# A change to a kernel

A Trainium2 kernel in Tile for eight cores. Each change is traced through the code before it is run; then its result is given, and at the end why.

## The inputs

From the reference program:

~~~python
kernel_name = 'mk_sandwich_d2_jaxref_r8_e1bb50'
~~~

The reference program's inputs, by name, type and shape, before any split over the cores:

~~~text
L0_attn_data: bfloat16 [2, 1024, 128]
L0_attn_W_qkv: bfloat16 [128, 3072]
L0_attn_b_qkv: bfloat16 [3072]
L0_attn_W_out: bfloat16 [1024, 128]
L0_attn_b_out: bfloat16 [128]
L0_ffn_enc_W: bfloat16 [128, 256]
L0_ffn_enc_b: bfloat16 [256]
L0_ffn_s2c_W: bfloat16 [256, 64]
L0_ffn_s2c_b: bfloat16 [64]
L0_ffn_rW1: bfloat16 [64, 64]
L0_ffn_rb1: bfloat16 [64]
L0_ffn_rW2: bfloat16 [64, 8]
L0_ffn_rb2: bfloat16 [8]
L0_ffn_We1: bfloat16 [8, 64, 128]
L0_ffn_be1: bfloat16 [8, 128]
L0_ffn_We2: bfloat16 [8, 128, 64]
L0_ffn_be2: bfloat16 [8, 64]
L0_ffn_c2s_W: bfloat16 [64, 256]
L0_ffn_c2s_b: bfloat16 [256]
L0_ffn_dec_W: bfloat16 [256, 128]
L0_ffn_dec_b: bfloat16 [128]
L0_ffn_ln_g: bfloat16 [128]
L0_ffn_ln_b: bfloat16 [128]
L1_attn_w_qkv: bfloat16 [384, 128]
L1_attn_b_qkv: bfloat16 [384]
L1_attn_w_o: bfloat16 [128, 128]
L1_attn_b_o: bfloat16 [128]
L1_ffn_Wr: bfloat16 [128, 8]
L1_ffn_W1: bfloat16 [8, 128, 512]
L1_ffn_b1: bfloat16 [8, 512]
L1_ffn_W2: bfloat16 [8, 512, 128]
L1_ffn_b2: bfloat16 [8, 128]
~~~

## The kernel

This version passes the check below. Lines that stand in the diff are not repeated here, as marked.

~~~python
import numpy as np
import ml_dtypes
import concourse.bass as bass
import concourse.tile as tile
from concourse import mybir
F32 = mybir.dt.float32
BF = mybir.dt.bfloat16
HF = mybir.dt.float16
I32 = mybir.dt.int32
U32 = mybir.dt.uint32
AF = mybir.ActivationFunctionType
ALU = mybir.AluOpType
AX = mybir.AxisListType
PSUM = bass.MemoryType.PSUM
def input_shard_spec():
    return {"L0_attn_data": ("core_a", None, None), "L0_attn_W_out": (("core_b", "hbm"), None)}
def kernel(tc, ins, outs):
# ... lines 18 to 34 stand in the diff
        tc.tile_pool(name="sm", bufs=4) as sm,
    ):
        def row1(ap):
# ... lines 38 to 47 stand in the diff
            in_=ins["L0_attn_W_qkv"][:, :].rearrange("d (s c) -> d s c", s=3)[:, :, bass.ds(qi * 256, 256)],
        )
        bqv = wp.tile([1, 3, 256], BF, name="bqv")
        nc.scalar.dma_start(
# ... lines 52 to 62 stand in the diff
        nc.gpsimd.memset(zrow[:], 0.0)
        bvc = wp.tile([2, 128], BF, name="bvc")
        nc.sync.dma_start(
            out=bvc[:],
            in_=ins["L0_attn_b_qkv"][2048:3072].rearrange("(n w) -> n w", w=128)[bass.ds(qi * 2, 2), :],
# ... lines 68 to 84 stand in the diff
            nonlocal o
            ro[key] = (o, n)
            nc.sync.dma_start(out=rows[0:1, o:o + n], in_=ap)
            o += n
        def R(key, i=0, w=None):
            a, n = ro[key]
            w = n if w is None else w
            return rows[0:1, a + i * w:a + i * w + w]
        addrow("b_out", row1(ins["L0_attn_b_out"][:]), 128)
        addrow("enc_b", row1(ins["L0_ffn_enc_b"][:]), 256)
        addrow("s2c_b", row1(ins["L0_ffn_s2c_b"][:]), 64)
        addrow("be2", ins["L0_ffn_be2"][:, :].rearrange("(a e) m -> a (e m)", a=1), 512)
        addrow("c2s_b", row1(ins["L0_ffn_c2s_b"][:]), 256)
# ... lines 98 to 119 stand in the diff
            nc.gpsimd.memset(send[:], 0.0)
            q = nc.sync
            q.dma_start(out=encw[:], in_=ins["L0_ffn_enc_W"][:, :])
            q.dma_start(out=s2cw[:], in_=ins["L0_ffn_s2c_W"][:, :].rearrange("(j p) d -> p j d", p=128))
            q.dma_start(out=rw1[0:64, :], in_=ins["L0_ffn_rW1"][:, :])
            q.dma_start(out=rw1[64:65, :], in_=row1(ins["L0_ffn_rb1"][:]))
            q.dma_start(out=rw2[0:64, :], in_=ins["L0_ffn_rW2"][:, :])
            q.dma_start(out=rw2[64:65, :], in_=row1(ins["L0_ffn_rb2"][:]))
# ... lines 128 to 146 stand in the diff
        def moments(src, n, tag):
            st = sm.tile([128, n, 6], F32, name="st_" + tag)
            mv = sm.tile([128, n, 2], F32, name="mv_" + tag)
            for b in range(n):
                nc.vector.bn_stats(st[:, b, :], src(b))
            for b in range(n):
                nc.vector.bn_aggr(mv[:, b, :], st[:, b, :])
            return mv
        def rsqrt(var, n, tag):
            rs = sm.tile([128, n], F32, name="rs_" + tag)
            v = sm.tile([128, n], F32, name="v_" + tag)
            nc.vector.tensor_scalar(v[:], var, 1e-5, None, ALU.add)
            nc.gpsimd.tensor_tensor(rs[:], v[:], mhalf[:, 0:n], ALU.pow)
            return rs
        def stats(src, n, tag):
            mv = moments(src, n, tag)
# ... lines 163 to 168 stand in the diff
            tc.tile_pool(name="psP", bufs=2, space=PSUM) as psP,
            tc.tile_pool(name="psY", bufs=1, space=PSUM) as psY,
            tc.tile_pool(name="pp", bufs=3) as pp,
        ):
            xnT = wp.tile([128, 1024], HF, name="xnT")
            for g in range(2):
                mv, rs = stats(lambda b: xk[:, g * 4 + b, :], 4, "a%d" % g)
                xn = wp.tile([128, 4, 128], HF, name="xn%d" % g)
                nmr = sm.tile([128, 4], F32, name="nmr%d" % g)
                nc.vector.scalar_tensor_tensor(nmr[:], mv[:, :, 0], -1.0, rs[:], ALU.mult, ALU.mult)
                tp = psP.tile([128, 512], HF, name="tp", tag="p")
                for b in range(4):
                    if b % 2:
                        nc.scalar.activation(xn[:, b, :], xk[:, g * 4 + b, :], AF.Identity, bias=nmr[:, b:b + 1], scale=rs[:, b:b + 1])
                    else:
                        norm(xn[:, b, :], xk[:, g * 4 + b, :], mv, rs, b)
                for b in range(4):
                    nc.tensor.transpose(tp[:, b * 128:(b + 1) * 128], xn[:, b, :], ident[:])
                nc.vector.tensor_copy(xnT[:, g * 512:(g + 1) * 512], tp[:])
            qT = wp.tile([128, 4, 2, 256], HF, name="qT")
            kT = wp.tile([128, 2, 1024], HF, name="kT")
            def chunk(c):
                return (qi + (1 + c)) % 4 if c < 3 else qi
            def proj_q(c):
                q_ps = psP.tile([128, 2, 256], F32, name="q_ps", tag="p")
                xq = xnT[:, bass.ds(chunk(c) * 256, 256)]
# ... lines 195 to 200 stand in the diff
                nc.tensor.matmul(k_ps[:], wqkv[:, 1, j * 128:(j + 1) * 128], xnT[:, g * 512:(g + 1) * 512])
                if eng == 0:
                    nc.scalar.copy(kT[:, j, g * 512:(g + 1) * 512], k_ps[:])
                else:
                    nc.vector.tensor_copy(kT[:, j, g * 512:(g + 1) * 512], k_ps[:])
            def proj_v(k2):
                v_ps = psP.tile([128, 2, 4, 64], F32, name="v_ps", tag="p")
                for k in range(2):
                    kb = k2 * 2 + k
                    nc.tensor.matmul(v_ps[:, k, :, :], xnT[:, kb * 128:(kb + 1) * 128], wqkv[:, 2, :])
                nc.vector.tensor_copy(vA[:, k2 * 2:k2 * 2 + 2, :, 0:64], v_ps[:])
            S, P, O, Y, ON, OT = {}, {}, {}, {}, {}, {}
            def emit_S(g):
                u, cc = divmod(g, 4)
                c, j = divmod(u, 2)
                t = S[g] = psS.tile([128, 2, 2, 256], F32, name="S")
                for k in range(2):
                    kb = cc * 2 + k
                    for h in range(2):
                        nc.tensor.matmul(
                            t[:, h, k, :],
                            kT[h * 64:(h + 1) * 64, j, kb * 128:(kb + 1) * 128],
                            qT[h * 64:(h + 1) * 64, c, j, :],
                        )
            def emit_exp(g):
                u, cc = divmod(g, 4)
                if cc == 0:
                    P[u] = pp.tile([128, 2, 8, 256], BF, name="P")
                nc.scalar.activation(P[u][:, :, cc * 2:cc * 2 + 2, :], S.pop(g)[:], AF.Exp, scale=0.125)
            def emit_AV(g):
                u, cc = divmod(g, 4)
                c, j = divmod(u, 2)
                if cc == 0:
                    O[u] = psO.tile([128, 4, 65], F32, name="ops")
                    nc.tensor.matmul(O[u][:], ones[0:1, 0:128], zrow[0:1, 0:260], start=True, stop=False, skip_group_check=True)
                for k in range(2):
                    kb = cc * 2 + k
                    for h in range(2):
                        for qb in range(2):
                            nc.tensor.matmul(
                                O[u][:, qb * 2 + h, :],
                                P[u][:, h, kb, qb * 128:(qb + 1) * 128],
                                vA[:, kb, j * 2 + h, :],
                                start=False, stop=(kb == 7), skip_group_check=True,
                            )
            def post1(u):
                ops = O.pop(u)
                ri = sm.tile([128, 4], F32, name="ri")
                nc.vector.reciprocal(ri[:], ops[:, :, 64])
                on = ON[u] = wk.tile([128, 4, 64], HF, name="on")
                nc.vector.tensor_tensor(on[:], ops[:, :, 0:64], ri[:].unsqueeze(2).to_broadcast([128, 4, 64]), ALU.mult)
            def post2(u):
                on = ON.pop(u)
                tp = psP.tile([128, 256], HF, name="otp", tag="p")
                for qb in range(2):
                    nc.tensor.transpose(tp[:, qb * 128:(qb + 1) * 128], on[:, qb * 2:qb * 2 + 2, :].rearrange("p a b -> p (a b)"), ident[:])
                oT = OT[u] = wk.tile([128, 256], HF, name="oT")
                nc.vector.tensor_copy(oT[:], tp[:])
            def post3(u):
                c, j = divmod(u, 2)
                oT = OT.pop(u)
                for qb in range(2):
                    nc.tensor.matmul(
                        Y[c][:, qb, :], oT[:, qb * 128:(qb + 1) * 128], wout[:, j, :],
                        start=False, stop=(j == 1), skip_group_check=True,
                    )
                if j == 1 and c < 3:
                    nc.vector.tensor_copy(
                        send[:, bass.ds(grp * 4 + chunk(c), 1), :].rearrange("p a f -> p (a f)"),
                        Y[c][:].rearrange("p a b -> p (a b)"),
                    )
            yrow = wp.tile([1, 2, 256], HF, name="yrow")
            def bias_row():
                tb = psP.tile([128, 2], BF, name="tbv", tag="p")
                nc.tensor.transpose(tb[:], bvc[:], identb[0:2, 0:2])
                bvT = wp.tile([128, 2], BF, name="bvT")
                nc.vector.tensor_copy(bvT[:], tb[:])
                yc = psP.tile([1, 2, 128], F32, name="yc", tag="p")
                for rep in range(2):
                    for j in range(2):
                        nc.tensor.matmul(yc[:, rep, :], bvT[:, j:j + 1], wout[:, j, :], start=(j == 0), stop=(j == 1))
                nc.vector.tensor_copy(yrow[:, 0, :], yc[:].rearrange("a b c -> a (b c)"))
                nc.vector.tensor_tensor(yrow[:, 1, :], yc[:].rearrange("a b c -> a (b c)"), yrow[:, 0, :], ALU.subtract)
            def begin_y(c):
                yps = Y[c] = psY.tile([128, 2, 128], F32, name="yps")
                yf = yps[:].rearrange("p a b -> p (a b)")
                for i in range(2):
                    nc.tensor.matmul(yf, ones[0:1, 0:128], yrow[0:1, i, :], start=(i == 0), stop=False, skip_group_check=True)
                if c == 3:
                    for b in range(2):
                        nc.tensor.matmul(yps[:, b, :], ones[0:1, 0:128], R("b_out"), start=False, stop=False, skip_group_check=True)
            def add_recv():
                yf = Y[3][:].rearrange("p a b -> p (a b)")
                for s in range(4):
                    nc.tensor.matmul(
                        yf, ident[:], recv[:, bass.ds(grp * 4 + s, 1), :].rearrange("p a f -> p (a f)"),
                        start=False, stop=False, skip_group_check=True,
                    )
            def exchange():
                with tc.collective(replica_groups=[list(range(8))], shared_outs=[recv[:]], sems=1) as cc:
                    (rsem,) = cc.sems
                    cc.remote_dma_broadcast_einops(recv[:], send[:], remote_sem=rsem, rearrange="R p S f -> S p R f")
                    cc.wait_inc(rsem, 16, acquire=[recv[:]])
            w1T = wp.tile([128, 3, 128], BF, name="w1T")
            woT = wp.tile([128, 128], F32, name="woT")
            wop = wp.tile([128, 128], BF, name="wop")
            def prep_l1():
                tw = psP.tile([128, 3, 128], BF, name="tw", tag="p")
                for s in range(3):
                    nc.tensor.transpose(tw[:, s, :], wqkv1[:, s, :], identb)
                nc.vector.tensor_copy(w1T[:], tw[:])
                nc.gpsimd.tensor_copy(wop[:].rearrange("d (j h) -> d h j", h=8), wo1[:].rearrange("d (h j) -> d h j", h=8))
                two = psP.tile([128, 128], BF, name="two", tag="p")
# ... lines 314 to 356 stand in the diff
                    nc.vector.tensor_scalar(yc[:, b, :], y[:, b, :], mv[:, b, 0:1], None, ALU.subtract)
                xx = wp.tile([128, 2, 128], F32, name="x_" + tag)
                for b in range(2):
                    nc.vector.scalar_tensor_tensor(xx[:, b, :], yc[:, b, :], rs[:, b:b + 1], base[:, b, :], ALU.mult, ALU.add)
                mv, rs = stats(lambda b: xx[:, b, :], 2, tag + "2")
# ... lines 362 to 370 stand in the diff
            tp = ps.tile([128, 256], HF, name="tp_" + tag, tag="a")
            nT = wk.tile([128, 256], HF, name="nT_" + tag)
            for b in range(2):
                nc.tensor.transpose(tp[:, b * 128:(b + 1) * 128], n[:, b, :], ident[:])
            nc.vector.tensor_copy(nT[:], tp[:])
            return nT
        def gates(lg, dt, tag):
            mx = sm.tile([128, 2, 8], F32, name="mx_" + tag)
            ix = sm.tile([128, 2, 8], U32, name="ix_" + tag)
            for b in range(2):
                nc.vector.max(mx[:, b, :], lg[:, b, :])
            d = sm.tile([128, 2], F32, name="d_" + tag)
            nc.vector.tensor_tensor(d[:], mx[:, :, 0], mx[:, :, 1], ALU.subtract)
            t = sm.tile([128, 2], F32, name="t_" + tag)
            nc.scalar.activation(t[:], d[:], AF.Tanh, scale=0.5)
            for b in range(2):
                nc.vector.max_index(ix[:, b, :], mx[:, b, :], lg[:, b, :])
            e = sm.tile([128, 2, 2, 8], F32, name="e_" + tag)
            io = iota[:].unsqueeze(1).to_broadcast([128, 2, 8])
            for i in range(2):
                nc.vector.tensor_tensor(e[:, i, :, :], io, ix[:, :, i:i + 1].to_broadcast([128, 2, 8]), ALU.is_equal)
            a = sm.tile([128, 2, 2, 8], F32, name="ab_" + tag)
            nc.vector.tensor_tensor(a[:, 0, :, :], e[:, 0, :, :], e[:, 1, :, :], ALU.add)
            nc.vector.tensor_tensor(a[:, 1, :, :], e[:, 0, :, :], e[:, 1, :, :], ALU.subtract)
            h = sm.tile([128, 2, 2, 8], F32, name="hab_" + tag)
            nc.vector.tensor_scalar(h[:], a[:], 0.5, None, ALU.mult)
            g = sm.tile([128, 2, 8], dt, name="g_" + tag)
            for b in range(2):
                nc.vector.scalar_tensor_tensor(g[:, b, :], h[:, 1, b, :], t[:, b:b + 1], h[:, 0, b, :], ALU.mult, ALU.add)
            return g
        on1 = ones[0:1, 0:128]
        with (
            tc.tile_pool(name="psA", bufs=2, space=PSUM) as psA,
            tc.tile_pool(name="psB", bufs=2, space=PSUM) as psB,
            tc.tile_pool(name="psH", bufs=4, space=PSUM) as psH,
        ):
            ct = wk.tile([65, 256], HF, name="ct")
            nc.gpsimd.memset(ct[64:65, :], 1.0)
            rt = wk.tile([65, 256], HF, name="rt")
            nc.gpsimd.memset(rt[64:65, :], 1.0)
            enc = [psB.tile([128, 256], F32, name="enc%d" % i, tag="b") for i in range(2)]
            for i in range(2):
                nc.tensor.matmul(enc[i][:], R("enc_b", i, 128), ones[0:1, :], start=True, stop=False)
            n2T = transposed(psA, n2, "c")
            sp = [wk.tile([128, 256], HF, name="sp%d" % i) for i in range(2)]
            ct_ps = psA.tile([64, 256], F32, name="ct_ps", tag="a")
            nc.tensor.matmul(ct_ps[:], R("s2c_b"), ones[0:1, :], start=True, stop=False)
            for i in range(2):
                nc.tensor.matmul(enc[i][:], encw[:, i * 128:(i + 1) * 128], n2T[:], start=False, stop=True)
                nc.scalar.activation(sp[i][:], enc[i][:], AF.Sigmoid)
            for i in range(2):
                nc.tensor.matmul(ct_ps[:], s2cw[:, i, :], sp[i][:], start=False, stop=(i == 1))
            nc.vector.tensor_copy(ct[0:64, :], ct_ps[:])
            r_ps = psB.tile([64, 256], F32, name="r_ps", tag="b")
            nc.tensor.matmul(r_ps[:], rw1[:], ct[:])
# ... lines 426 to 448 stand in the diff
                nc.tensor.matmul(eo[:], on1, R("be2"), start=True, stop=False, skip_group_check=True)
                eos.append(eo)
            egs = []
            for b in range(2):
                eo = eos[b]
                for e in range(8):
                    nc.tensor.matmul(eo[:, e, :], hT[:, e, b * 128:(b + 1) * 128], we2[:, e, :], start=False, stop=True, skip_group_check=True)
# ... lines 456 to 468 stand in the diff
            for b in range(2):
                nc.tensor.matmul(de_ps[:, b, :], on1, R("dec_b"), start=(b == 0), stop=False, skip_group_check=True)
            for i in range(2):
                nc.tensor.matmul(smp[i][:], c2sw[:, i * 128:(i + 1) * 128], of[:], start=False, stop=True)
                nc.scalar.activation(sp2[i][:], smp[i][:], AF.Sigmoid)
            for i in range(2):
                for b in range(2):
# ... lines 476 to 482 stand in the diff
            for b in range(2):
                nc.vector.scalar_tensor_tensor(w[:, b, :], de[:, b, :], mv[:, b, 0:1], lng[:, 0, :], ALU.subtract, ALU.mult)
            for b in range(2):
                nc.vector.scalar_tensor_tensor(z[:, b, :], w[:, b, :], rs[:, b:b + 1], lng[:, 1, :], ALU.mult, ALU.add)
            x2, n3, _, _ = mid(z, x1, "b")
            kvp = [psB.tile([128, 256], F32, name="kv%d" % b, tag="b") for b in range(2)]
            for b in range(2):
                nc.tensor.matmul(kvp[b][:], on1, R("b1qkv")[:, 128:384], start=True, stop=False)
            q_ps = psH.tile([128, 256], F32, name="q1_ps", tag="h")
            nc.tensor.matmul(q_ps[:], R("b1qkv")[:, 0:128], ones[0:1, :], start=True, stop=False)
            y1_ps = psH.tile([128, 2, 128], F32, name="y1_ps", tag="h")
            for b in range(2):
                nc.tensor.matmul(y1_ps[:, b, :], on1, R("b_o"), start=(b == 0), stop=False, skip_group_check=True)
            n3T = transposed(psA, n3, "f")
            kv = [wk.tile([128, 256], HF, name="kvs%d" % b) for b in range(2)]
            for b in range(2):
                nc.tensor.matmul(kvp[b][:], n3T[:, b * 128:(b + 1) * 128], w1T[:, 1:3, :].rearrange("p a b -> p (a b)"), start=False, stop=True)
            nc.scalar.copy(kv[0][:], kvp[0][:])
            nc.vector.tensor_copy(kv[1][:], kvp[1][:])
            nc.tensor.matmul(q_ps[:], w1T[:, 0, :], n3T[:], start=False, stop=True)
            q1 = wk.tile([128, 256], HF, name="q1")
            KV_ps = psA.tile([128, 128], F32, name="KV_ps", tag="a")
            for b in range(2):
# ... lines 506 to 582 stand in the diff
                nc.vector.tensor_scalar(ac[:, b, :], acc[:, b, :], mv[:, b, 0:1], None, ALU.subtract)
            x4 = wp.tile([128, 2, 128], BF, name="x4")
            for b in range(2):
                nc.vector.scalar_tensor_tensor(x4[:, b, :], ac[:, b, :], rs[:, b:b + 1], x3[:, b, :], ALU.mult, ALU.add)
            xa = wp.tile([128, 8, 256], BF, name="xa")
            with tc.collective(replica_groups=[list(range(8))], shared_outs=[xa[:]], sems=1) as cc:
                (fsem,) = cc.sems
                cc.remote_dma_broadcast_einops(xa[:], x4[:].rearrange("p b d -> p (b d)"), remote_sem=fsem, repeat="R p f -> S p R f")
                cc.wait_inc(fsem, 16, acquire=[xa[:]])
            for n, eng in ((0, nc.sync), (1, nc.scalar)):
                eng.dma_start(
# ... lines 594 to 596 stand in the diff
~~~

## The check

Each version is built for the chip and then run in the instruction-level simulator with its race detector on. The run must end, and the outputs must be finite and agree with the reference within bounds. A version can fail by a data race, a semaphore race, a deadlock, NaN or inf, wrong values, a read of memory that it has not written, or a refusal by the build. The simulator fills memory that was never written with NaN and refuses most reads of bytes that still belong to an earlier tile. Tile gives a tile its slot at its first write; tiles of one tag take their slots in the order in which the code first writes them, while other ready work may be reordered; a deadlock over slots is found when the kernel is built.

## Change 1, to the kernel above

~~~diff
--- before.py
+++ after.py
@@ -18,17 +18,10 @@
     nc = tc.nc
     out = outs[0]
     x = ins["L0_attn_data"]
-    pid = nc.partition_id()
-    grp = pid // 4
-    qi = pid % 4
     eye = np.eye(128, dtype=np.float32)
     hm = (np.arange(128)[:, None] % 8 == np.arange(128)[None, :] % 8).astype(np.float32)
-    ind = np.zeros((128, 512), np.float32)
-    for a in (0, 64):
-        ind[a, 0:256] = 1.0
-        ind[a + 1, 256:512] = 1.0
     c_ident = nc.inline_tensor(eye.astype(np.float16), name="own_ident")
-    c_misc = nc.inline_tensor(np.concatenate([eye, hm, ind], axis=1).astype(ml_dtypes.bfloat16), name="own_misc")
+    c_misc = nc.inline_tensor(np.concatenate([eye, hm], axis=1).astype(ml_dtypes.bfloat16), name="own_misc")
     with (
         tc.tile_pool(name="wp", bufs=1) as wp,
         tc.tile_pool(name="wk", bufs=2) as wk,
@@ -38,10 +31,13 @@
             return ap.rearrange("(a n) -> a n", a=1)
         xk = wp.tile([128, 8, 128], BF, name="xk")
         xs = x[0].rearrange("(p b) d -> p b d", p=128)
-        for hh in range(2):
-            nc.sync.dma_start(out=xk[:, hh * 4:hh * 4 + 4, :], in_=xs[:, hh * 4:hh * 4 + 4, :])
+        for hh, eng in ((0, nc.sync), (1, nc.scalar)):
+            eng.dma_start(out=xk[:, hh * 4:hh * 4 + 4, :], in_=xs[:, hh * 4:hh * 4 + 4, :])
         ident = wp.tile([128, 128], HF, name="ident")
         nc.sync.dma_start(out=ident[:], in_=c_ident[:, :])
+        pid = nc.partition_id()
+        grp = pid // 4
+        qi = pid % 4
         wqkv = wp.tile([128, 3, 256], BF, name="wqkv")
         nc.scalar.dma_start(
             out=wqkv[:],
@@ -52,11 +48,12 @@
             out=bqv[:],
             in_=row1(ins["L0_attn_b_qkv"][:]).rearrange("a (s c) -> a s c", s=3)[:, :, bass.ds(qi * 256, 256)],
         )
-        nc.scalar.preload_act_table(AF.Exp)
+        dum = wp.tile([1, 4], F32, name="dum")
         ones = wp.tile([1, 256], BF, name="ones")
         nc.gpsimd.memset(ones[:], 1.0)
         vA = wp.tile([128, 8, 4, 65], HF, name="vA")
         nc.gpsimd.memset(vA[:, :, :, 64:65], 1.0)
+        nc.scalar.activation(dum[0:1, 0:1], ones[0:1, 0:1], AF.Exp)
         mhalf = wp.tile([128, 4], F32, name="mhalf")
         nc.gpsimd.memset(mhalf[:], -0.5)
         zrow = wp.tile([1, 260], BF, name="zrow")
@@ -68,17 +65,16 @@
         )
         wout = wp.tile([128, 2, 128], BF, name="wout")
         nc.sync.dma_start(out=wout[:], in_=ins["L0_attn_W_out"][:, :].rearrange("(j p) d -> p j d", p=128))
-        misc = wp.tile([128, 768], BF, name="misc")
+        misc = wp.tile([128, 256], BF, name="misc")
         nc.sync.dma_start(out=misc[:], in_=c_misc[:, :])
         identb = misc[:, 0:128]
         hmask = misc[:, 128:256]
-        ind = misc[:, 256:768]
         xo = wp.tile([128, 2, 128], BF, name="xo")
         nc.sync.dma_start(
             out=xo[:],
             in_=x[0].rearrange("(p q b) d -> p q b d", p=128, q=4)[:, bass.ds(qi, 1), :, :],
         )
-        rows = wp.tile([1, 4096], BF, name="rows")
+        rows = wp.tile([1, 2048], BF, name="rows")
         ro = {}
         o = 0
         def addrow(key, ap, n):
@@ -98,22 +94,24 @@
         addrow("dec_b", row1(ins["L0_ffn_dec_b"][:]), 128)
         addrow("b1qkv", row1(ins["L1_attn_b_qkv"][:]), 384)
         addrow("b_o", row1(ins["L1_attn_b_o"][:]), 128)
-        addrow("b2", ins["L1_ffn_b2"][:, :].rearrange("(a e) d -> a (e d)", a=1), 1024)
+        b2 = wp.tile([8, 128], BF, name="b2")
+        nc.sync.dma_start(out=b2[:], in_=ins["L1_ffn_b2"][:, :])
         encw = wp.tile([128, 256], BF, name="encw")
         s2cw = wp.tile([128, 2, 64], BF, name="s2cw")
         rw1 = wp.tile([65, 64], BF, name="rw1")
         rw2 = wp.tile([65, 8], BF, name="rw2")
         we1 = wp.tile([65, 8, 128], BF, name="we1")
         we2 = wp.tile([128, 8, 64], BF, name="we2")
-        c2sw = wp.tile([64, 256], BF, name="c2sw")
+        c2sw = wp.tile([128, 256], BF, name="c2sw")
         decw = wp.tile([128, 2, 128], BF, name="decw")
         lng = wp.tile([128, 2, 128], BF, name="lng")
         wqkv1 = wp.tile([128, 3, 128], BF, name="wqkv1")
         wo1 = wp.tile([128, 128], BF, name="wo1")
         wr = wp.tile([128, 8], BF, name="wr")
-        w1 = wp.tile([128, 8, 512], BF, name="w1")
+        w1 = wp.tile([128, 8, 512], HF, name="w1")
+        w1a = wp.tile([128, 8, 512], BF, name="w1a")
+        w1b = wp.tile([128, 8, 512], BF, name="w1b")
         w2 = wp.tile([128, 8, 4, 128], BF, name="w2")
-        b1r = wp.tile([128, 8, 128], BF, name="b1r")
         send = wp.tile([128, 8, 256], HF, name="send")
         recv = wp.tile([128, 8, 256], HF, name="recv")
         def late_loads():
@@ -128,19 +126,21 @@
             q.dma_start(out=we1[0:64, :, :], in_=ins["L0_ffn_We1"][:, :, :].rearrange("e m h -> m e h"))
             q.dma_start(out=we1[64:65, :, :].rearrange("a e h -> a (e h)"), in_=ins["L0_ffn_be1"][:, :].rearrange("(a e) h -> a (e h)", a=1))
             q.dma_start(out=we2[:], in_=ins["L0_ffn_We2"][:, :, :].rearrange("e h m -> h e m"))
-            q.dma_start(out=c2sw[:], in_=ins["L0_ffn_c2s_W"][:, :])
+            for a in range(2):
+                q.dma_start(out=c2sw[a * 64:(a + 1) * 64, :], in_=ins["L0_ffn_c2s_W"][:, :])
             q.dma_start(out=decw[:], in_=ins["L0_ffn_dec_W"][:, :].rearrange("(j p) d -> p j d", p=128))
             for i, k in enumerate(("L0_ffn_ln_g", "L0_ffn_ln_b")):
                 q.dma_start(out=lng[:, i, :], in_=row1(ins[k][:]).to_broadcast([128, 128]))
             q.dma_start(out=wqkv1[:], in_=ins["L1_attn_w_qkv"][:, :].rearrange("(j p) d -> p j d", p=128))
             q.dma_start(out=wo1[:], in_=ins["L1_attn_w_o"][:, :])
             q.dma_start(out=wr[:], in_=ins["L1_ffn_Wr"][:, :])
-            for a in range(2):
-                q.dma_start(
-                    out=b1r[a * 64:a * 64 + 2, :, :],
-                    in_=ins["L1_ffn_b1"][:, a * 256:(a + 1) * 256].rearrange("e (n w) -> n e w", n=2),
-                )
-            q.dma_start(out=w1[:], in_=ins["L1_ffn_W1"][:, :, :].rearrange("e d h -> d e h"))
+            W1 = ins["L1_ffn_W1"]
+            q.dma_start(out=w1a[1:128, :, :], in_=W1[:, 1:128, :].rearrange("e d h -> d e h"))
+            q.dma_start(out=w1a[0:1, :, :].rearrange("a e h -> a (e h)"), in_=ins["L1_ffn_b1"][:, :].rearrange("(a e) h -> a (e h)", a=1))
+            nc.gpsimd.memset(w1b[0:1, :, :], 0.0)
+            q.dma_start(out=w1b[1:128, :, :], in_=W1[:, 0:1, :].rearrange("e a h -> a e h").to_broadcast([127, 8, 512]))
+            for e in range(8):
+                nc.gpsimd.tensor_tensor(w1[:, e, :], w1a[:, e, :], w1b[:, e, :], ALU.subtract)
             q.dma_start(out=w2[:], in_=ins["L1_ffn_W2"][:, :, :].rearrange("e (n p) d -> p e n d", p=128))
         iota = wp.tile([128, 8], U32, name="iota")
         nc.gpsimd.iota(iota[:], [[1, 8]], base=0, channel_multiplier=0)
@@ -163,6 +163,9 @@
             return mv, rsqrt(mv[:, :, 1], n, tag)
         def norm(dst, src, mv, rs, b):
             nc.vector.tensor_scalar(dst, src, mv[:, b, 0:1], rs[:, b:b + 1], ALU.subtract, ALU.mult)
+        ET = mybir.EngineType
+        order = tc.manual_schedule(engines={ET.PE, ET.Activation, ET.DVE})
+        order.__enter__()
         with (
             tc.tile_pool(name="psS", bufs=2, space=PSUM) as psS,
             tc.tile_pool(name="psO", bufs=1, space=PSUM) as psO,
@@ -195,6 +198,10 @@
                 for j in range(2):
                     nc.tensor.matmul(q_ps[:, j, :], bqv[0:1, 0, j * 128:(j + 1) * 128], ones[0:1, :], start=True, stop=False)
                     nc.tensor.matmul(q_ps[:, j, :], wqkv[:, 0, j * 128:(j + 1) * 128], xq, start=False, stop=True)
+                    if c == 0 and j == 0:
+                        nc.vector.tensor_copy(qT[:, 0, 0, :], q_ps[:, 0, :])
+                if c == 0:
+                    return q_ps
                 nc.vector.tensor_copy(qT[:, c, :, :], q_ps[:])
             def proj_k(j, g, eng):
                 k_ps = psP.tile([128, 512], F32, name="k_ps", tag="p")
@@ -314,43 +321,51 @@
                 nc.tensor.transpose(two[:], wop[:], identb)
                 nc.vector.tensor_copy(woT[:], two[:])
             fill = {g: [] for g in range(40)}
+            early = {g: [] for g in range(40)}
             proj_k(0, 0, 0)
-            proj_q(0)
+            q0 = proj_q(0)
             proj_k(0, 1, 1)
             emit_S(0)
             emit_S(1)
-            fill[0] += [lambda: proj_k(1, 0, 1), lambda: proj_k(1, 1, 1), lambda: proj_v(0), late_loads]
-            fill[1] += [lambda: proj_v(1)]
-            fill[2] += [lambda: proj_v(2)]
-            fill[3] += [lambda: proj_v(3)]
-            fill[4] += [bias_row, lambda: begin_y(0)]
-            fill[5] += [lambda: proj_q(1)]
+            nc.vector.tensor_copy(qT[:, 0, 1, :], q0[:, 1, :])
+            fill[0] += [lambda: proj_k(1, 0, 1), lambda: proj_k(1, 1, 1), late_loads]
+            fill[1] += [lambda: proj_v(0), lambda: proj_v(1)]
+            fill[2] += [lambda: proj_v(2), lambda: proj_v(3)]
+            fill[5] += [bias_row, lambda: begin_y(0)]
+            fill[4] += [lambda: proj_q(1)]
             fill[9] += [lambda: proj_q(2)]
             fill[13] += [lambda: proj_q(3)]
-            fill[18] += [prep_l1]
+            fill[22] += [prep_l1]
             for c in range(1, 4):
                 fill[8 * c + 4] += [lambda c=c: begin_y(c)]
             for u in range(7):
-                fill[4 * u + 5] += [lambda u=u: post1(u)]
-                fill[4 * u + 6] += [lambda u=u: post2(u)]
-                fill[4 * u + 7] += [lambda u=u: post3(u)]
+                d = 2 if u == 0 else 0
+                early[4 * u + 5 + d] += [lambda u=u: post1(u)]
+                fill[4 * u + 6 + d] += [lambda u=u: post2(u)]
+                fill[4 * u + 7 + d] += [lambda u=u: post3(u)]
             fill[24 + 3] += [exchange]
+            av = {0: 3, 1: 4, 2: 5, 3: 6, 4: 7, 5: 7, 6: 8, 7: 8}
             for g in range(32):
                 emit_exp(g)
+                todo = [a for a in range(31) if av.get(a, a + 1) == g]
+                for f in early[g]:
+                    f()
+                for a in todo:
+                    emit_AV(a)
+                for f in fill[g]:
+                    f()
                 if g + 2 < 32:
                     emit_S(g + 2)
-                if g >= 1:
-                    emit_AV(g - 1)
-                for f in fill[g]:
-                    f()
-            nc.scalar.preload_act_table(AF.Sigmoid)
-            add_recv()
+            nc.scalar.activation(dum[0:1, 1:2], P[7][0:1, 0, 7, 0:1], AF.Sigmoid)
             emit_AV(31)
             post1(7)
+            add_recv()
             post2(7)
             post3(7)
             yps = Y[3]
-            def mid(y, base, tag, keep=None):
+            n4 = wp.tile([128, 2, 128], HF, name="n4")
+            nc.gpsimd.memset(n4[:, :, 0:1], 1.0)
+            def mid(y, base, tag, n=None):
                 mv, rs = stats(lambda b: y[:, b, :], 2, tag + "1")
                 yc = wk.tile([128, 2, 128], F32, name="yc_" + tag)
                 for b in range(2):
@@ -362,9 +377,11 @@
                 xc = wk.tile([128, 2, 128], F32, name="xc_" + tag)
                 for b in range(2):
                     nc.vector.tensor_scalar(xc[:, b, :], xx[:, b, :], mv[:, b, 0:1], None, ALU.subtract)
-                n = wk.tile([128, 2, 128], HF, name="n_" + tag)
-                nc.vector.tensor_scalar(n[:, 0, :], xc[:, 0, :], rs[:, 0:1], None, ALU.mult)
-                nc.scalar.activation(n[:, 1, :], xc[:, 1, :], AF.Copy, scale=rs[:, 1:2])
+                lo = 0 if n is None else 1
+                if n is None:
+                    n = wk.tile([128, 2, 128], HF, name="n_" + tag)
+                nc.vector.tensor_scalar(n[:, 0, lo:], xc[:, 0, lo:], rs[:, 0:1], None, ALU.mult)
+                nc.scalar.activation(n[:, 1, lo:], xc[:, 1, lo:], AF.Copy, scale=rs[:, 1:2])
                 return xx, n, xc, rs
             x1, n2, _, _ = mid(yps, xo, "a")
         def transposed(ps, n, tag):
@@ -426,23 +443,26 @@
             nc.scalar.activation(rt[0:64, :], r_ps[:], AF.Tanh)
             hT = wk.tile([128, 8, 256], HF, name="hT")
             hp = []
-            for e2 in range(4):
+            def emit_h0(e2):
                 h_ps = psH.tile([128, 2, 256], F32, name="h_ps", tag="h")
                 for e in range(2):
                     nc.tensor.matmul(h_ps[:, e, :], we1[:, e2 * 2 + e, :], ct[:])
                 hp.append(h_ps)
-                if e2 == 0:
-                    lg = psA.tile([128, 2, 8], F32, name="lg", tag="a")
-                    for b in range(2):
-                        nc.tensor.matmul(lg[:, b, :], rt[:, b * 128:(b + 1) * 128], rw2[:])
+            def relu(e2):
+                nc.scalar.activation(hT[:, e2 * 2:e2 * 2 + 2, :], hp[e2][:], AF.Relu)
+            emit_h0(0)
+            emit_h0(1)
+            lg = psA.tile([128, 2, 8], F32, name="lg", tag="a")
+            for b in range(2):
+                nc.tensor.matmul(lg[:, b, :], rt[:, b * 128:(b + 1) * 128], rw2[:])
+            emit_h0(2)
+            emit_h0(3)
+            relu(0)
+            relu(1)
             g = gates(lg, HF, "m0")
-            for e2 in range(4):
-                dst = hT[:, e2 * 2:e2 * 2 + 2, :]
-                if e2 == 1:
-                    nc.vector.tensor_scalar(dst, hp[e2][:], 0.0, None, ALU.max)
-                else:
-                    nc.scalar.activation(dst, hp[e2][:], AF.Relu)
-            of_ps = psA.tile([64, 256], F32, name="of_ps", tag="a")
+            relu(2)
+            relu(3)
+            of_ps = psA.tile([128, 256], F32, name="of_ps", tag="a")
             eos = []
             for b in range(2):
                 eo = psH.tile([128, 8, 64], F32, name="eo", tag="h")
@@ -456,13 +476,16 @@
                 eg = wk.tile([128, 8, 64], HF, name="eg")
                 nc.vector.tensor_tensor(eg[:], eo[:], g[:, b, :].unsqueeze(2).to_broadcast([128, 8, 64]), ALU.mult)
                 egs.append(eg)
-            for b in range(2):
-                for e in range(8):
-                    nc.tensor.matmul(of_ps[:, b * 128:(b + 1) * 128], egs[b][:, e, :], ident[:], start=(e == 0), stop=(e == 7))
             smp = [psB.tile([128, 256], F32, name="sm%d" % i, tag="b") for i in range(2)]
             for i in range(2):
                 nc.tensor.matmul(smp[i][:], R("c2s_b", i, 128), ones[0:1, :], start=True, stop=False)
-            of = wk.tile([64, 256], HF, name="of")
+            for b in range(2):
+                for e in range(0, 8, 2):
+                    nc.tensor.matmul(
+                        of_ps[:, b * 128:(b + 1) * 128], egs[b][:, e:e + 2, :].rearrange("p a m -> p (a m)"), ident[:],
+                        start=(e == 0), stop=(e == 6),
+                    )
+            of = wk.tile([128, 256], HF, name="of")
             nc.vector.tensor_copy(of[:], of_ps[:])
             sp2 = [wk.tile([128, 256], HF, name="sp2%d" % i) for i in range(2)]
             de_ps = psA.tile([128, 2, 128], F32, name="de_ps", tag="a")
@@ -476,7 +499,7 @@
                     nc.tensor.matmul(de_ps[:, b, :], sp2[i][:, b * 128:(b + 1) * 128], decw[:, i, :], start=False, stop=(i == 1), skip_group_check=True)
             de = wk.tile([128, 2, 128], F32, name="de")
             nc.scalar.activation(de[:], de_ps[:], AF.Sigmoid)
-            nc.scalar.preload_act_table(AF.Gelu)
+            nc.scalar.activation(dum[0:1, 2:3], de[0:1, 0, 0:1], AF.Gelu)
             mv, rs = stats(lambda b: de[:, b, :], 2, "d")
             w = wk.tile([128, 2, 128], F32, name="w")
             z = wk.tile([128, 2, 128], F32, name="z")
@@ -506,77 +529,76 @@
                 nc.tensor.matmul(KV_ps[:], kv[b][:, 128:256], kv[b][:, 0:128], start=(b == 0), stop=(b == 1))
             KVf = wk.tile([128, 128], F32, name="KVf")
             nc.vector.tensor_tensor(KVf[:], KV_ps[:], hmask, ALU.mult)
-            nc.scalar.copy(q1[:], q_ps[:])
+            nc.scalar.activation(q1[:], q_ps[:], AF.Copy, scale=64.0)
             G_ps = psA.tile([128, 128], F32, name="G_ps", tag="a")
             nc.tensor.matmul(G_ps[:], KVf[:], woT[:])
-            G = wk.tile([128, 2, 128], BF, name="G")
-            nc.scalar.copy(G[:, 0, :], G_ps[:])
-            nc.vector.tensor_tensor(G[:, 1, :], G_ps[:], G[:, 0, :], ALU.subtract)
-            Ga = wp.tile([128, 8, 2, 128], BF, name="Ga")
+            G = wk.tile([128, 128], HF, name="G")
+            nc.vector.tensor_scalar(G[:], G_ps[:], 1.0 / 64, None, ALU.mult)
+            Ga = wp.tile([128, 8, 128], HF, name="Ga")
             with tc.collective(replica_groups=[list(range(8))], shared_outs=[Ga[:]], sems=1) as cc:
                 (gsem,) = cc.sems
-                cc.remote_dma_broadcast_einops(
-                    Ga[:].rearrange("p r a f -> p r (a f)"), G[:].rearrange("p a f -> p (a f)"), remote_sem=gsem, repeat="R p f -> S p R f"
-                )
+                cc.remote_dma_broadcast_einops(Ga[:], G[:], remote_sem=gsem, repeat="R p f -> S p R f")
                 cc.wait_inc(gsem, 16, acquire=[Ga[:]])
             for b in range(2):
                 for s in range(4):
-                    for a in range(2):
-                        nc.tensor.matmul(
-                            y1_ps[:, b, :], q1[:, b * 128:(b + 1) * 128],
-                            Ga[:, bass.ds(grp * 4 + s, 1), a, :].rearrange("p a f -> p (a f)"),
-                            start=False, stop=(s == 3 and a == 1), skip_group_check=True,
-                        )
-            x3, n4, n4c, n4rs = mid(y1_ps, x2, "g")
+                    nc.tensor.matmul(
+                        y1_ps[:, b, :], q1[:, b * 128:(b + 1) * 128],
+                        Ga[:, bass.ds(grp * 4 + s, 1), :].rearrange("p a f -> p (a f)"),
+                        start=False, stop=(s == 3), skip_group_check=True,
+                    )
+            warm = psH.tile([128, 128], F32, name="warm", tag="h")
+            for i in range(36):
+                nc.tensor.matmul(warm[:], ident[:], ident[:])
+            x3, _, n4c, n4rs = mid(y1_ps, x2, "g", n4)
         with (
             tc.tile_pool(name="psA2", bufs=2, space=PSUM) as psA,
             tc.tile_pool(name="psG", bufs=2, space=PSUM) as psG,
             tc.tile_pool(name="psE", bufs=2, space=PSUM) as psE,
         ):
-            def bias1(e):
-                t = psG.tile([128, 4, 256], F32, name="h1", tag="g")
-                for a in range(2):
-                    nc.tensor.matmul(
-                        t[:, a * 2:a * 2 + 2, :].rearrange("p n f -> p (n f)"), b1r[a * 64:a * 64 + 2, e, :], ind[a * 64:a * 64 + 2, :],
-                        start=True, stop=False, skip_group_check=True,
-                    )
-                return t
-            hs = {0: bias1(0), 1: bias1(1)}
             n4T = transposed(psA, n4, "h")
             n4l = wk.tile([128, 2, 128], HF, name="n4l")
             for b in range(2):
                 nc.vector.scalar_tensor_tensor(n4l[:, b, :], n4c[:, b, :], n4rs[:, b:b + 1], n4[:, b, :], ALU.mult, ALU.subtract)
-            n4lT = transposed(psA, n4l, "l")
             acc = wp.tile([128, 2, 128], F32, name="acc")
             def emit_h(e):
+                h = psG.tile([128, 4, 256], F32, name="h1", tag="g")
                 for n in range(4):
-                    nc.tensor.matmul(hs[e][:, n, :], w1[:, e, n * 128:(n + 1) * 128], n4T[:], start=False, stop=(n % 2 == 1), skip_group_check=True)
+                    nc.tensor.matmul(h[:, n, :], w1[:, e, n * 128:(n + 1) * 128], n4T[:])
                 ge = wk.tile([128, 4, 256], HF, name="ge")
-                nc.scalar.activation(ge[:], hs[e][:], AF.Gelu)
+                nc.scalar.activation(ge[:], h[:], AF.Gelu)
                 return ge
             def emit_y(e, ge):
                 ye = psE.tile([128, 2, 128], F32, name="ye", tag="e")
                 for b in range(2):
-                    nc.tensor.matmul(ye[:, b, :], on1, R("b2", e, 128), start=True, stop=False)
                     for n in range(4):
-                        nc.tensor.matmul(ye[:, b, :], ge[:, n, b * 128:(b + 1) * 128], w2[:, e, n, :], start=False, stop=(n == 3))
+                        nc.tensor.matmul(ye[:, b, :], ge[:, n, b * 128:(b + 1) * 128], w2[:, e, n, :], start=(n == 0), stop=(n == 3))
                 for b in range(2):
-                    if e == 0:
-                        nc.vector.tensor_scalar(acc[:, b, :], ye[:, b, :], g1[:, b, e:e + 1], None, ALU.mult)
-                    else:
-                        nc.vector.scalar_tensor_tensor(acc[:, b, :], ye[:, b, :], g1[:, b, e:e + 1], acc[:, b, :], ALU.mult, ALU.add)
+                    prev = gb if e == 0 else acc
+                    nc.vector.scalar_tensor_tensor(acc[:, b, :], ye[:, b, :], g1[:, b, e:e + 1], prev[:, b, :], ALU.mult, ALU.add)
             ges = {0: emit_h(0)}
+            n4lT = transposed(psA, n4l, "l")
             lg1 = psA.tile([128, 2, 8], F32, name="lg1", tag="a")
             for b in range(2):
                 for a, nT in enumerate((n4T, n4lT)):
                     nc.tensor.matmul(lg1[:, b, :], nT[:, b * 128:(b + 1) * 128], wr[:], start=(a == 0), stop=(a == 1))
             g1 = gates(lg1, F32, "m1")
+            ges[1] = emit_h(1)
+            g1h = sm.tile([128, 2, 8], HF, name="g1h")
+            nc.vector.tensor_copy(g1h[:], g1[:])
+            gT_ps = psA.tile([8, 2, 128], HF, name="gT_ps", tag="a")
+            for b in range(2):
+                nc.tensor.transpose(gT_ps[:, b, :], g1h[:, b, :], ident[:])
+            gT = wk.tile([8, 2, 128], HF, name="gT")
+            nc.vector.tensor_copy(gT[:], gT_ps[:])
+            gb_ps = psA.tile([128, 2, 128], F32, name="gb_ps", tag="a")
+            for b in range(2):
+                nc.tensor.matmul(gb_ps[:, b, :], gT[:, b, :], b2[:])
+            gb = wk.tile([128, 2, 128], F32, name="gb")
+            nc.vector.tensor_copy(gb[:], gb_ps[:])
             for e in range(8):
-                if e < 7:
-                    ges[e + 1] = emit_h(e + 1)
+                emit_y(e, ges.pop(e))
                 if e < 6:
-                    hs[e + 2] = bias1(e + 2)
-                emit_y(e, ges.pop(e))
+                    ges[e + 2] = emit_h(e + 2)
             mv, rs = stats(lambda b: acc[:, b, :], 2, "i")
             ac = wk.tile([128, 2, 128], F32, name="ac")
             for b in range(2):
@@ -594,3 +616,4 @@
                     out=out[n].rearrange("(p b) d -> p (b d)", p=128),
                     in_=xa[:, n * 4:(n + 1) * 4, :].rearrange("p a f -> p (a f)"),
                 )
+        order.__exit__(None, None, None)
~~~

### Trace

1. Hunks in diff order.
   - Partition id moved below the `xk` and `ident` loads; `c_misc` loses `ind`; half of `xk` loads from `nc.scalar`.
   - Table preloads become activations into `dum`.
   - `misc` shrinks to 256 columns and `rows` to 2048; `b2` becomes an [8,128] tile.
   - `c2sw` grows to 128 partitions; `w1` is HF, built from `w1a` and `w1b`; `b1r` goes.
   - `manual_schedule` is entered for PE, Activation and DVE.
   - `proj_q(0)` is split around its copies.
   - `fill`, `early` and `av` are re-timed; `add_recv` moves.
   - `mid` takes `n`; `n4` has column 0 set to 1.0.
   - FFN 0: `emit_h0`/`relu` order, `of_ps` on 128 partitions.
   - `G` and `Ga` become single HF with a factor of 64; `warm` is added.
   - FFN 1: bias matmuls removed, `gb` added, the loop re-timed.

2. Do `qi` and `grp` exist before use? The first use is `bass.ds(qi * 256, 256)` in the `wqkv` load, just after the moved lines. `grp` is first needed in `post3`. Both are named in time.

3. `rows` capacity: 128 + 256 + 64 + 512 + 256 + 128 + 384 + 128 = 1856. That fits in 2048, and `R("b2")` has no remaining caller. `ind`, `b1r` and `hs` also have none.

4. `dum` reads. Exp reads `ones[0:1, 0:1]`, memset one line earlier. Sigmoid reads `P[7][0:1, 0, 7, 0:1]`; `emit_exp(31)` has u=7, cc=3 and writes index 6:8, so index 7 is written. Gelu reads `de`, written on the line above. The three outputs are separate columns, and nothing reads them.

5. SBUF growth: `w1a` and `w1b` add 16 KiB per partition; `rows`, `misc` and `b1r` give back 7 KiB; the rest is small. The Trainium skill states about 208 KiB usable for a partition; the full sum is not formed.

6. Is every byte of `w1` sourced? `w1a[1:128]` gets W1 rows 1..127; `w1a[0:1]` gets b1 as 4096 elements. `w1b[0:1]` is zero, and `w1b[1:128]` is W1 row 0 broadcast from a [1,8,512] view. The GpSimd subtract covers each `e` with SBUF operands, which is legal. So row 0 is b1, and row d is W1[d]-W1[0].

7. Does that preserve the values? `n4` column 0 is 1.0 and columns 1..127 are normalised. `xc` subtracts the mean, so the 128 entries sum to zero and n[0] = -sum of the others. Then sum over d≥1 of n[d](W1[d]-W1[0]) + b1 equals n·W1 + b1. `lo` is 1 in both writes of `mid`, and the memset fills column 0, so the transpose reads no unwritten bytes.

8. Does the router now see a wrong column 0? `n4l` is `n4c*n4rs - n4`, which is n[0]-1 there, and `n4c` keeps its full column. Adding the two products gives n[0] again. The low part now carries an fp16 rounding of about 2^-12 relative on that one column, times one entry of `wr`. A flipped near-tie is possible but unlikely, since `q1` and `kv` already carry fp16 rounding.

9. `proj_q(0)`: q_ps is 2×256×4 = 2048 B, one bank. The DVE copy of `q_ps[:, 0, :]` is traced between the j=0 and j=1 matmuls. Can PE write while DVE reads? Tile serialises two engines on one bank of a tensor, so j=1 waits. Its start clears bits, not the finished data. `q0[:, 1, :]` is copied before `fill[0]`; S(4), the first reader of qT j=1, is emitted at g=2. The psP slots are k_ps, q_ps, then k_ps again after the scalar copy, so there is no cycle.

10. Attention loop with fixed engine order and psO at one buffer.
   - g=3: AV(0) opens O[0]; g=4, 5 and 6 do AV(1), AV(2) and AV(3).
   - g=7: `early[7]` runs post1(0) first, then AV(4) opens O[1], then AV(5). g=8: AV(6), AV(7).
   - g=9: post1(1), then AV(8) opens O[2].
   - g=29: post1(6), then AV(28). g=31: AV(30); AV(31) follows the loop.
   
   Each opening comes after the reads of the tile before it. `vA` is complete by fill[2], ahead of AV(0).

11. psY, one buffer. begin_y(0) is in fill[5]; post3(0) in fill[9]; post3(1), with its copy to `send`, in fill[11]; begin_y(1) in fill[12]. For c=2, post3(5) is in fill[27], appended before `exchange`. begin_y(3) is in fill[28], and post3(6) in fill[31]. Slots are not held across a cycle. proj_q(1) at fill[4] precedes S(8), emitted at g=6; proj_q(3) at 13 precedes S(24) at 22.

12. pp with three buffers: P[3] is first written at g=12, and P[0]'s last AV was at g=6. `on`: post1(0) at 7, post2(0) at 8, post1(1) at 9; two slots are enough. `add_recv` on PE waits for `recv`, whose senders depend on earlier copies; post2(7) follows, and post3(7) still ends the group, with `stop=(j == 1)`.

13. FFN 0. psH has four slots: four h_ps, then eo0 and eo1, which reuse those freed by relu(0) and relu(1). ACT runs relu 0, relu 1, the Tanh in `gates`, relu 2, relu 3. The Tanh needs `lg`, traced on PE before emit_h0(2), so PE never needs a later ACT result first. psA: `lg` is read by `max_index` before `de_ps` is written.

14. `of_ps`: lhsT [128, (2×64)] with the identity puts expert pairs on partitions a*64+m, accumulated over e=0,2,4,6. `c2sw` holds the same rows at both halves, so K=128 adds the even and odd sums. The b=1 start clears the bank's bits only after b=0 has finished, and nothing accumulates there again.

15. G: `q1` is scaled by 64 and `G` by 1/64, so the product is unchanged. fp16 overflow would need a projection above about 1023 or a G above about four million. One fp16 copy replaces a bf16 hi/lo pair, costing roughly 2^-12 relative, like `q1` itself. `Ga` is [128,8,128] against `G` [128,128], the same form as `xa`.

16. `warm` takes a freed psH slot, reads `ident` and is never read; it follows the last use of `y1_ps` on PE.

17. FFN 1. Banks: psA 2, psG 2×2, psE 2, eight in all. psA order is tp_h, tp_l, lg1, gT_ps, gb_ps, the last three each reusing a slot whose copy or `max_index` comes earlier on DVE. gT is [8,2,128]; the `gb` matmul has K=8 from partition 0 in both operands. Gates sum with b2, replacing the per-expert bias.

18. Loop: ge0 and ge1 exist; e=0 does emit_y(0), then emit_h(2) into ge0's slot; e=5 makes ge7; e=6 and 7 only consume. `prev` is `gb` at e=0 and `acc` after, with one PSUM tensor per instruction. `ye` starts at n=0 for each b, sequentially in one bank.

19. Open: how `manual_schedule` treats collectives and pool changes is not printed, and the Trainium skill does not say. Program order as traced has no cycle. The riskiest new access is the full-width read of `n4` and `w1` with the replaced column and row 0, closed by `nc.gpsimd.memset(n4[:, :, 0:1], 1.0)` and the b1 load into `w1a[0:1]`. No certain fault was found. The forecast is a pass, with router flips and a refusal or cycle under the fixed order as the residual risks.

Verdict before the run: it passes the check (chance of passing: 82 in 100).

### Result

The version passed the check.

## Why change 1 passed

A near version deadlocked:

~~~text
concourse.bass_interp.DeadlockException: Deadlock detected!
Tile ops_477 (needed by I-478, InstMatmult from kernel.py::242) is waiting for a slot of tag 'ops' (without tag= or offset=, a tile's tag is its name) of pool 'psO' (bufs=1); all of that tag's slots are held by ops_425.
If the tiles on a line above must be live at the same time, raise bufs= for their tag or give some of them another tag.
Core 0, ins I-479, InstMatmult from kernel.py::247 deadlocked waiting for instruction I-478, InstMatmult from kernel.py::242 to start in instruction I-479
[cut]
~~~

From that version to this one:

~~~diff
--- before.py
+++ after.py
@@ -322,4 +322,5 @@
                 nc.vector.tensor_copy(woT[:], two[:])
             fill = {g: [] for g in range(40)}
+            early = {g: [] for g in range(40)}
             proj_k(0, 0, 0)
             q0 = proj_q(0)
@@ -340,5 +341,5 @@
             for u in range(7):
                 d = 2 if u == 0 else 0
-                fill[4 * u + 5 + d] += [lambda u=u: post1(u)]
+                early[4 * u + 5 + d] += [lambda u=u: post1(u)]
                 fill[4 * u + 6 + d] += [lambda u=u: post2(u)]
                 fill[4 * u + 7 + d] += [lambda u=u: post3(u)]
@@ -348,12 +349,10 @@
                 emit_exp(g)
                 todo = [a for a in range(31) if av.get(a, a + 1) == g]
-                if g == 7:
-                    for f in fill[g]:
-                        f()
+                for f in early[g]:
+                    f()
                 for a in todo:
                     emit_AV(a)
-                if g != 7:
-                    for f in fill[g]:
-                        f()
+                for f in fill[g]:
+                    f()
                 if g + 2 < 32:
                     emit_S(g + 2)
~~~

The easiest place to break is the single `ops` slot: `psO` has `bufs=1`, and `emit_AV` opens `O[u]` with the `zrow` matmul whenever `cc == 0`. That matmul can only take the slot once `post1(u - 1)` has read the earlier tile. The line that keeps it right is `for f in early[g]:`, which runs before `emit_AV(a)`.

In the near version `post1` sat in `fill[g]`, and only `g == 7` ran `fill` first. At g=9, `emit_AV(8)` opens `O[2]` while `post1(1)` is still behind it. `fill[9]` moreover holds `proj_q(2)` before `post1(1)`. On PE, the `proj_q(2)` matmuls stand behind `emit_AV(8)`; on DVE, the `qT` copy that needs them stands ahead of `post1(1)`. With the PE and DVE order fixed by `manual_schedule`, that closes a cycle.

The message names the first half: `ops_477` needs the slot held by `ops_425`, and matmul I-479 waits for I-478. It names neither g nor the DVE side, so g=9 and the `qT` copy are likely. The slot rule comes from the message; the cycle comes from the code. In the passing version g=9 runs `post1(1)`, `emit_AV(8)`, then `proj_q(2)`.

On a chip. No chip run of this version is shown, and a pass in the simulator leaves that open.

The trace in hindsight. The forecast was right. Step 10 decided it, with "g=9: post1(1), then AV(8) opens O[2]" and the same order up to g=29. It covers the order that the near version lacks, though it does not name the `proj_q(2)` copy on DVE that makes the opposite order a cycle. Step 4 has one false detail: the memset of `ones` stands three lines above the Exp activation, not one. The write still comes first, so its conclusion holds. Step 19 left the behaviour of `manual_schedule` open, resting on no printed line; the run settles that this order builds and ends. It also settles, for the check's inputs only, the router doubt of step 8 and the precision doubt of step 15, and that the unfinished space sum of step 5 fits.

To carry over. Where engine order is fixed by hand and a PSUM tag has one slot, check at every reopening that the read freeing the slot is issued before the new first write, and that no copy ahead of that read on its engine needs a matmul queued behind that write.
